# Edge-loop synchronisation reworked: fewer per-block semaphores between the PE, ScalarE, VectorE and GpSimd, with reordered steps and range additions one step later

A Trainium2 kernel in raw Bass, reviewed for correctness before it was run.

## The reference

~~~python
import numpy as np
import jax
import jax.numpy as jnp
def _softmax(x, axis=-1):
    return jax.nn.softmax(x, axis=axis)
def _gelu(x):
    return jax.nn.gelu(x, approximate=True)
def _silu(x):
    return jax.nn.silu(x)
def _sigmoid(x):
    return jax.nn.sigmoid(x)
def _layernorm(x, axis=-1, eps=1e-05):
    m = jnp.mean(x, axis=axis, keepdims=True)
    v = jnp.var(x, axis=axis, keepdims=True)
    return (x - m) / jnp.sqrt(v + eps)
def _scatter_add(tgt, idx, src, axis=0):
    return tgt.at[idx].add(src)
def _segment_sum(src, seg, n):
    return jax.ops.segment_sum(src, seg, n)
kernel_name = 'mk_gnn_resnorm_d1_gnn_r8_42d599'
def setup_inputs(seed: int=0):
    np.random.seed(seed)
    _w = jnp.asarray
    def _rec_inputs():
        import jax
        import jax.numpy as jnp
        _gk = jax.random.key(seed)
        x = -0.000202 + 1 * jax.random.normal(jax.random.fold_in(_gk, 1), (6250, 128), jnp.float32)
        src = jax.random.randint(jax.random.fold_in(_gk, 2), (100000,), 0, 6250, jnp.int32)
        dst = jnp.minimum((6250 * jax.random.uniform(jax.random.fold_in(_gk, 3), (100000,)) ** 2.0).astype(jnp.int32), 49999)
        _o = jnp.argsort(dst, stable=True)
        src = src[_o]
        dst = dst[_o]
        return (x, src, dst)
    x, src, dst = _rec_inputs()
    def _L0_gnn_setup():
        import jax, jax.numpy as jnp
        import numpy as np
        N_NODES = 6250
        N_EDGES = 100000
        NODE_DIM = 128
        HIDDEN = 256
        def _glorot(key, shape):
            fan_in, fan_out = (shape[0], shape[1])
            lim = np.sqrt(6.0 / (fan_in + fan_out)).astype(np.float32)
            return jax.random.uniform(key, shape, jnp.float32, -lim, lim)
        key = jax.random.key(seed)
        ks = jax.random.split(key, 12)
        node_features = jax.random.normal(ks[0], (N_NODES, NODE_DIM), jnp.float32)
        edge_index = jax.random.randint(ks[1], (2, N_EDGES), 0, N_NODES, jnp.int64)
        return {'node_features': node_features, 'edge_index': edge_index, 'Wm1': _glorot(ks[2], (2 * NODE_DIM, HIDDEN)), 'bm1': jnp.zeros((HIDDEN,), jnp.float32), 'Wm2': _glorot(ks[3], (HIDDEN, HIDDEN)), 'bm2': jnp.zeros((HIDDEN,), jnp.float32), 'Wm3': _glorot(ks[4], (HIDDEN, NODE_DIM)), 'bm3': jnp.zeros((NODE_DIM,), jnp.float32), 'Wn1': _glorot(ks[5], (2 * NODE_DIM, HIDDEN)), 'bn1': jnp.zeros((HIDDEN,), jnp.float32), 'Wn2': _glorot(ks[6], (HIDDEN, NODE_DIM)), 'bn2': jnp.zeros((NODE_DIM,), jnp.float32)}
    _L0_gnn_all = _L0_gnn_setup()
    _L0_gnn_in = {k: v for k, v in _L0_gnn_all.items() if k in ('Wm1', 'bm1', 'Wm2', 'bm2', 'Wm3', 'bm3', 'Wn1', 'bn1', 'Wn2', 'bn2')}
    del _L0_gnn_all
    return {'x': x, 'src': src, 'dst': dst, 'L0_gnn_Wm1': _L0_gnn_in['Wm1'], 'L0_gnn_bm1': _L0_gnn_in['bm1'], 'L0_gnn_Wm2': _L0_gnn_in['Wm2'], 'L0_gnn_bm2': _L0_gnn_in['bm2'], 'L0_gnn_Wm3': _L0_gnn_in['Wm3'], 'L0_gnn_bm3': _L0_gnn_in['bm3'], 'L0_gnn_Wn1': _L0_gnn_in['Wn1'], 'L0_gnn_bn1': _L0_gnn_in['bn1'], 'L0_gnn_Wn2': _L0_gnn_in['Wn2'], 'L0_gnn_bn2': _L0_gnn_in['bn2']}
def reference(x, src, dst, L0_gnn_Wm1, L0_gnn_bm1, L0_gnn_Wm2, L0_gnn_bm2, L0_gnn_Wm3, L0_gnn_bm3, L0_gnn_Wn1, L0_gnn_bn1, L0_gnn_Wn2, L0_gnn_bn2):
    import jax
    import jax.numpy as jnp
    def _L0_gnn_ref(node_features, edge_index, Wm1, bm1, Wm2, bm2, Wm3, bm3, Wn1, bn1, Wn2, bn2):
        import jax, jax.numpy as jnp
        import numpy as np
        N_NODES = 6250
        N_EDGES = 100000
        NODE_DIM = 128
        HIDDEN = 256
        def _glorot(key, shape):
            fan_in, fan_out = (shape[0], shape[1])
            lim = np.sqrt(6.0 / (fan_in + fan_out)).astype(np.float32)
            return jax.random.uniform(key, shape, jnp.float32, -lim, lim)
        num_nodes = node_features.shape[0]
        row, col = (edge_index[0], edge_index[1])
        msg_in = jnp.concatenate([node_features[row], node_features[col]], axis=-1)
        h = jax.nn.relu(msg_in @ Wm1 + bm1)
        h = jax.nn.relu(h @ Wm2 + bm2)
        messages = h @ Wm3 + bm3
        agg = jax.ops.segment_sum(messages, col, num_segments=num_nodes)
        count = jax.ops.segment_sum(jnp.ones((messages.shape[0],), messages.dtype), col, num_segments=num_nodes)
        agg = agg / jnp.clip(count, 1.0)[:, None]
        node_in = jnp.concatenate([node_features, agg], axis=-1)
        upd = jax.nn.relu(node_in @ Wn1 + bn1) @ Wn2 + bn2
        return node_features + upd
    edge_index = jnp.stack([src, dst])
    x = _layernorm(x + _L0_gnn_ref(x, edge_index, L0_gnn_Wm1, L0_gnn_bm1, L0_gnn_Wm2, L0_gnn_bm2, L0_gnn_Wm3, L0_gnn_bm3, L0_gnn_Wn1, L0_gnn_bn1, L0_gnn_Wn2, L0_gnn_bn2), axis=-1)
    return x
_drawn_inputs = setup_inputs
def setup_inputs(seed=0):
    import zlib
    import numpy as np
    out = dict(_drawn_inputs(seed))
    spreads = {'L0_gnn_bm1': (0.0, 0.79),
     'L0_gnn_bm2': (0.0, 0.382),
     'L0_gnn_bm3': (0.0, 0.382),
     'L0_gnn_bn1': (0.0, 0.1),
     'L0_gnn_bn2': (0.0, 0.1)}
    factors = {}
    for name, (base, spread) in spreads.items():
        noise = np.random.default_rng([zlib.crc32(name.encode()), seed]).standard_normal(out[name].shape)
        drawn = base * np.exp(spread * noise) if base else spread * noise
        out[name] = jnp.asarray(drawn.astype(out[name].dtype))
    for name, factor in factors.items():
        out[name] = (out[name] * factor).astype(out[name].dtype)
    return out
~~~

## The kernel before

This version passed the check below.

Parts that the change does not touch are left out, as marked.

~~~python
from contextlib import ExitStack
import numpy as np
import concourse.bass as bass
from concourse import mybir
F32 = mybir.dt.float32
F32R = mybir.dt.float32r
I32 = mybir.dt.int32
I16 = mybir.dt.int16
ALU = mybir.AluOpType
ACT = mybir.ActivationFunctionType
AX = mybir.AxisListType
P = 128
TB = 2
EB = TB * P
U = 4
R = 4
RB = 4
RC = 2
AHEAD = 2
BACK = 5
XB = 7
XA = 5
SPAN = 64
STRIDE = 96
QUARTER = 32
EPS = 1e-5
WHY = "worked out from nodes' numbers"
def gnn_layer(nc, x, src, dst, Wm1, bm1, Wm2, bm2, Wm3, bm3, Wn1, bn1, Wn2, bn2, out):
    N, D = x.shape
    (E,) = src.shape
    H = Wm1.shape[1]
    KH = H // P
    NW = -(-N // P)
    NLAST = N - (NW - 1) * P
    NBE = -(-E // EB)
    NB = -(-NBE // U) * U
    GR = 4
    BG = NB // GR
    NI = NB // U
    PAD_DST = NW * P - 1
    GW = 4
    NG = -(-NW // GW)
    HC = H + 2
    NFE = (NW * P - 1) // SPAN
# ... lines 45 to 47 left out
    a_table = nc.dram_tensor("a_table", [NW * P, H], F32, kind="Internal").ap()
    b_table = nc.dram_tensor("b_table", [(NW * P + SPAN) * 2, H], F32, kind="Internal").ap()
    rel_dram = nc.dram_tensor("rel_dram", [NB, EB], I16, kind="Internal").ap()
    mm_dram = nc.dram_tensor("mm_dram", [NB, 2], I32, kind="Internal").ap()
    with ExitStack() as ctx:
        def sb(name, shape, dt):
            return ctx.enter_context(nc.sbuf_tensor(name, shape, dt))
        def sem(name):
            return ctx.enter_context(nc.semaphore(name))
# ... lines 57 to 89 left out
        FAR = 2
        FURTHER = U
        WORK = 11910
        work = sb("work", [P, WORK], F32)
        bank = [ctx.enter_context(nc.psum_tensor(f"bank{i}", [P, 512], F32)) for i in range(4)]
        sums = ctx.enter_context(nc.psum_tensor("sums", [P, 1024], F32))
        bank += [sums[:, 0:512], sums[:, 512:1024]]
        bank += [ctx.enter_context(nc.psum_tensor(f"bank{i}", [P, 512], F32)) for i in range(6, 8)]
        SUM = 4
# ... lines 99 to 171 left out
        F_ROW, F_UPD = 5, 4
        F_HID = ((2, 3), (6, 7))
# ... lines 174 to 224 left out
        s_bz = sem("s_b_end_stored")
        s_zero = sem("s_agg_zeroed")
        s_g = [sem(f"s_gathered{k}") for k in range(R)]
        s_rc = [sem(f"s_rel_loaded{c}") for c in range(RC)]
        s_bw = [sem(f"s_b_win_loaded{c}") for c in range(RB)]
        s_bf = sem("s_b_far_loaded")
        s_ta = sem("s_a_transposed")
        s_ot = [sem(f"s_onehot_t_made{k}") for k in range(U)]
        s_otf = sem("s_far_onehot_t_made")
        s_ex = sem("s_expanded")
        s_exf = sem("s_far_expanded")
        s_h1h = sem("s_h1_hi")
        s_h1l = [sem(f"s_h1_lo{k}") for k in range(U)]
        s_w2 = sem("s_h2_product")
        s_bits = sem("s_banks_written")
        s_sz = sem("s_sum_bank_zeroed")
        s_h2h = sem("s_h2_hi")
        s_h2l = [sem(f"s_h2_lo{k}") for k in range(U)]
        s_ohm = sem("s_further_onehot_made")
        s_mask = sem("s_quarter_masks")
        s_wrap = sem("s_edges_wrapped")
        s_sg = sem("s_segments_summed")
        s_sgm = sem("s_further_segments_summed")
        s_add = sem("s_sums_added")
        s_fw = sem("s_wn2_loaded")
        s_xr = [sem(f"s_x_again_loaded{k}") for k in range(3)]
        s_f1 = sem("s_count_clamped")
        s_f2 = sem("s_count_inverted")
# ... lines 253 to 286 left out
        TWICE = (XA, XA + 3)
# ... lines 288 to 290 left out
        X_LAST = [NG - 1, NG - 2, NG - 3]
        assert x_groups(NG) == sorted(X_LAST) and all(g >= XB + x for x in range(NG - 3) for g in (XB + x,)
                                                      if x not in x_groups(g))
        X_ORDER = [k for k in range(NG - 3)] + X_LAST
# ... lines 295 to 298 left out
        BOTH = (NG - 4) // 3 * 3
# ... lines 300 to 318 left out
        def bodies(e, body):
            body(0)
            body(1)
            with nc.Fori(2, NI - 1, engines=bass.OrderedEngineSet([e.engine]), head_slot={e.engine: 0}) as i:
                body(i)
            body(NI - 1)
        def there(i, k):
            return not isinstance(i, int) or 0 <= U * i + k < NBE
        def steps(i, back=BACK):
            return range(U + back) if isinstance(i, int) and i == NI - 1 else range(U)
        def words_of(i, back=BACK):
            return -(-len(steps(i, back)) // U) * U
        def nth(i, k, each=1):
            return i * each + k // U * each + each
        def load_words(e, words, first, n, top):
            return nc.values_load_multi_w_load_instructions(
                words[0:1, bass.ds(first, n)], engines=[e.engine], min_val=0, max_val=top,
                skip_runtime_bounds_check_because=WHY)[1]
        def within(v, low, top):
            return nc.s_assert_within(v, low, top, skip_runtime_bounds_check_because=WHY)
        ACT_TOP = PAD_DST + 2**13 * NFE
        PE_TOP = NFE + 128 * (NW - 1) + 2**13
        DVE_TOP = 255 + 256 + 512 * NFE + 2**16 * (NW - 1) + 2**22
# ... lines 342 to 352 left out
        NPAIR = pair(NG - 1, (size(NG - 1) + 1) // 2 - 1)
        block = ctx.enter_context(nc.Block())
        @block.sync
        def _(sp):
            def load_x(g):
# ... lines 358 to 360 left out
                else:
                    sp.wait_ge(s_xz, 1)
                    sp.dma_start(f_x[0:NLAST, NW - 1, :], x[N - NLAST:N, :]).then_inc(s_x[g], 16)
            load_x(0)
            sp.dma_start(w_stage[:, 0:2 * H].rearrange("p (k h) -> p k h", k=2),
# ... lines 366 to 386 left out
            for t in range(TB):
                sp.dma_start(b2_bc[:, t, :], bm2.partition_broadcast(P)).then_inc(s_b2, 16)
            sp.dma_start(w3[:, :, :], Wm3.rearrange("(k p) d -> p k d", p=P)).then_inc(s_w3, 16)
            for k in range(2):
# ... lines 391 to 427 left out
            def body(i):
                first = load_words(sp, words_sp, i * U, U, PAD_DST)
                for k in range(U):
                    if there(i, k - RB):
                        sp.wait_ge(s_ex, i * U + (k - RB + (2 if k % 2 == 0 else 1)))
                    if k % 2 == 0:
                        sp.dma_start(rel[:, k // 2, :].rearrange("p (b e) -> p b e", b=2),
                                     rel_dram[bass.ds(i * U + k, 2), :].partition_broadcast(P)
                                     ).then_inc(s_rc[k // 2], 16)
                    if there(i, k):
                        if not isinstance(i, int) or i > 0:
                            sp.wait_ge(s_g[k % R], nth(i, k, 16 * TB))
                        sp.dma_start(b_win[:, k % RB, :].bitcast(F32),
                                     b_table[bass.ds(first[k] * 2, P), :]).then_inc(s_bw[k % RB], 16)
# ... lines 442 to 462 left out
        def _(pool):
# ... lines 464 to 468 left out
            pool.memset(edges_in[:, (2 * GR - 1) * EB:2 * GR * EB], 0).then_inc(s_pad, 1)
            pool.memset(f_x[:, NW - 1, :], 0.0).then_inc(s_xz, 1)
            pool.memset(ones2[:, :].bitcast(F32), 0.0).then_inc(s_zeros, 1)
            for rows in (b3_rows, bn2_rows):
                pool.memset(rows[:, :].bitcast(F32), 0.0).then_inc(s_zeros, 1)
            pool.wait_ge(s_zeros, 4)
            pool.memset(ones2[0:2, :].bitcast(F32), 1.0).then_inc(s_const, 1)
            pool.memset(h2_hi[:, :, :, H:HC].bitcast(F32), 1.0).then_inc(s_const, 1)
            pool.iota(node_half_i[:, :], pattern=[[P, NFE + 1]], base=0, channel_multiplier=1,
                      allow_small_or_imprecise_dtypes=True).then_inc(s_const, 1)
# ... lines 479 to 490 left out
            pool.memset(words_act[0:1, :], 0).then_inc(s_wz, 1)
            pool.memset(words_pe[0:1, :], 0).then_inc(s_wz, 1)
            pool.memset(words_dve[0:1, :], 0).then_inc(s_wz, 1)
            pool.memset(row_step[0:1, :], 2).then_inc(s_wz, 1)
            pool.memset(row_far[0:1, :], 0).then_inc(s_const, 1)
# ... lines 496 to 508 left out
            for k in range(2):
                pool.wait_ge(s_as[k], 16 * ((NG + 1 - k) // 2))
            pool.wait_ge(s_bs[2], 16 * b_uses(2, NG))
            pool.wait_ge(s_ec, GR)
            for b in range(NBE):
                if b >= R:
                    pool.wait_ge(s_ta, b - R + 1)
                for t in range(TB):
                    pool.indirect_dma_start(a_edge[:, b % R * TB + t, :], None, a_table,
                                            bass.IndirectOffsetOnAxis(ap=src_idx[:, b * TB + t:b * TB + t + 1],
                                                                      axis=0)
                                            ).then_inc(s_g[b % R], 16)
            pool.wait_ge(s_w2, NBE)
            for k in range(2):
                pool.memset(f_row[k].bitcast(F32), 0.0).then_inc(s_frz, 1)
        @block.scalar
        def _(act):
            act.wait_ge(s_w, 16)
            act.copy(wab[:, 0, :], w_stage[:, 0:2 * H]).then_inc(s_hi, 1)
            def edge_columns(n, col):
                for g in range(GR):
                    act.wait_ge(s_et, n * GR + g // 2 * 2 + 2)
                    act.copy(col[:, g * BG * TB:(g + 1) * BG * TB].rearrange("p (b t) -> p t b", t=TB),
                             bank[6 + g // 2][:, g % 2 * TB * BG:(g % 2 + 1) * TB * BG]
                             .rearrange("p (t b) -> p t b", t=TB)).then_inc(s_ec, 1)
            def b_hi(k):
                n = size(k)
# ... lines 536 to 552 left out
            for g in range(NG + 1):
                n = size(g)
                if n:
                    act.wait_ge(s_xt, g + 1)
                    if g >= XB:
                        act.wait_ge(s_hx, g - XB + 1)
                    act.copy(x_part(g, 0), in_pairs(bank[g % 2], n)).then_inc(s_xh, 1)
                if g == 3:
                    act.wait_ge(s_wn, 16)
                    act.copy(wna[:, 0, :], wn1[:, 0, :]).then_inc(s_hi, 1)
                if g == 4:
                    edge_columns(0, src_idx)
                if g == 5:
# ... lines 566 to 568 left out
                    act.wait_ge(s_rows, 16)
                    act.copy(rows_hi[0:2, :].bitcast(F32R), rows_in[0:2, :]).then_inc(s_hi, 1)
                    act.wait_ge(s_bn1, 16 * KH)
                if g == 7:
# ... lines 573 to 587 left out
            act.reg_mov(more, 1)
            def load_far(word):
                with act.If(word > 2**13 - 1):
                    with act.Fori(1, within(word >> 13, 1, NFE) + 1) as j:
                        act.wait_ge(s_exf, more)
                        act.reg_add(more, more, 1)
                        node = within((word & (2**13 - 1)) + j * SPAN, 0, NW * P)
                        act.dma_start(b_far[:, :].bitcast(F32), b_table[bass.ds(node * 2, P), :]
                                      ).then_inc(s_bf, 16)
            def body(i):
                if isinstance(i, int) and i == 0:
                    load_far(load_words(act, words_act, 0, 1, ACT_TOP)[0])
                far = load_words(act, flags_act, i, 1, NFE)[0]
                for k in steps(i):
                    if there(i, k - AHEAD - 1):
                        act.wait_ge(s_w2, i * U + (k - AHEAD))
                        act.activation(h2_hi[:, (k - AHEAD - 1) % U, :, 0:H],
                                       bank[H2[(k - AHEAD - 1) % U]][:, :].rearrange("p (t h) -> p t h", t=TB),
                                       ACT.Relu).then_inc(s_h2h, 1)
                    if there(i, k):
                        if there(i, k - U):
                            act.wait_ge(s_h2l[k % U], nth(i, k - U))
                        act.copy(bank[H2[k % U]][:, :], b2_bc[:, :, :].rearrange("p t h -> p (t h)")
                                 )
                        act.wait_ge(s_ex, i * U + (k + 1))
                        act.activation(h1[:, k % U, 0, :], bank[k % 2][:, :], ACT.Relu).then_inc(s_h1h, 1)
                    if there(i, k) and there(i, k + 1):
                        with act.If(far > 0):
                            load_far(load_words(act, words_act, i * U + (k + 1), 1, ACT_TOP)[0])
            bodies(act, body)
            def put_hx(g):
                for h in range(KH):
                    act.copy(bank[F_HID[g % 2][h]][:, 0:size(g) * P],
                             hx[h][:, g * GW * P:(g * GW + size(g)) * P]).then_inc(s_fse, 1)
            act.wait_ge(s_hxa, 2 * NG)
            act.wait_ge(s_fm, 1)
            put_hx(0)
            for g in range(NG + 4):
                n = size(g)
                if n:
# ... lines 628 to 630 left out
                    for h in range(KH):
                        act.copy(f_feat[:, g % 2, h, 0:n * P], bank[h][:, 0:n * P]).then_inc(s_fc, 1)
                    if g == 0:
                        act.wait_ge(s_frz, 2)
                    act.copy(f_row[g % 2][0:2, 0:n * P], bank[F_ROW][0:2, 0:n * P]).then_inc(s_fr, 1)
                n = size(g - 1)
                if n:
                    act.wait_ge(s_fh, g)
                    for h in range(KH):
                        act.activation(f_hid(g - 1, h), bank[F_HID[(g - 1) % 2][h]][:, 0:n * P],
                                       ACT.Relu).then_inc(s_fhr, 1)
                if size(g + 1):
                    if g >= 1:
# ... lines 644 to 646 left out
                if n and not by_dve(g - 4):
                    act.wait_ge(s_fnb, g - 3)
                    for w in range(n):
                        ins = act.activation(f_out(g - 4)[:, w, :], f_y(g - 4)[:, w * D:(w + 1) * D], ACT.Identity,
                                             bias=f_nb[:, k, w:w + 1], scale=f_rs[:, k, w:w + 1])
                    ins.then_inc(s_fo, 1)
                n = size(g - 3)
                if n:
# ... lines 655 to 657 left out
        def _(dve):
# ... lines 659 to 721 left out
            def copy_wc():
# ... lines 723 to 725 left out
                dve.wait_ge(s_b3, 1)
                dve.tensor_tensor(wc_lo, bank[1][:, :], wc_hi.bitcast(F32), ALU.subtract).then_inc(s_wcc, 1)
                dve.tensor_copy(b3_hi[0:2, :].bitcast(F32R), bank[0][0:2, H:2 * H]).then_inc(s_b3, 1)
                dve.wait_ge(s_b3, 2)
# ... lines 730 to 739 left out
            def ranges_and_spans():
                dve.wait_ge(s_row, 16)
                dve.tensor_single_scalar(row_quarter[0:1, :], lowest, 5, ALU.arith_shift_right).then_inc(s_rw, 1)
                dve.tensor_copy(words_sp[0:1, :], lowest).then_inc(s_rw, 1)
                dve.tensor_tensor(far, highest, lowest, ALU.subtract).then_inc(s_rw, 1)
                dve.wait_ge(s_rw, 3)
                dve.tensor_scalar(row_third[0:1, :], row_quarter[0:1, :], 171.0, None, ALU.mult).then_inc(s_rw, 1)
# ... lines 747 to 750 left out
            def first_words():
# ... lines 752 to 759 left out
                dve.tensor_single_scalar(row_more[0:1, :], row_more[0:1, :], 7, ALU.arith_shift_right
                                         ).then_inc(s_wz, 1)
                dve.tensor_tensor(row_step[0:1, 0:NBE - 1], row_start[0:1, 1:NBE], row_start[0:1, 0:NBE - 1],
                                  ALU.subtract).then_inc(s_wz, 1)
            def whole_words():
                dve.wait_ge(s_wz, 6)
                at_pe, at_dve = words_pe[0:1, BACK + 1:BACK + 1 + NB], words_dve[0:1, BACK:BACK + NB]
                dve.tensor_scalar(row_cross[0:1, :], row_more[0:1, :], 1.0, None, ALU.min).then_inc(s_wz, 1)
                dve.scalar_tensor_tensor(at_pe, row_more[0:1, :], 128.0, at_pe, ALU.mult, ALU.add).then_inc(s_wz, 1)
                dve.scalar_tensor_tensor(at_dve, row_more[0:1, :], float(2**16), row_start[0:1, :],
                                         ALU.mult, ALU.add).then_inc(s_wz, 1)
                dve.wait_ge(s_wz, 9)
                dve.scalar_tensor_tensor(row_end[0:1, :], row_step[0:1, :], 0.0, row_cross[0:1, :],
                                         ALU.not_equal, ALU.max).then_inc(s_wz, 1)
                dve.tensor_tensor(words_pe[0:1, 0:NB], words_pe[0:1, 0:NB], far, ALU.add).then_inc(s_wz, 1)
                dve.scalar_tensor_tensor(words_dve[0:1, 0:NB], row_far[0:1, 1:1 + NB], 512.0,
                                         words_dve[0:1, 0:NB], ALU.mult, ALU.add).then_inc(s_wz, 1)
                dve.wait_ge(s_wz, 12)
                dve.tensor_tensor(row_half[0:1, :], row_end[0:1, :], row_cross[0:1, :], ALU.is_gt).then_inc(s_wz, 1)
                dve.scalar_tensor_tensor(at_dve, row_end[0:1, :], 256.0, at_dve, ALU.mult, ALU.add
                                         ).then_inc(s_wz, 1)
                dve.scalar_tensor_tensor(at_pe, row_end[0:1, :], float(2**13), at_pe, ALU.mult, ALU.add
                                         ).then_inc(s_rw, 1)
                dve.wait_ge(s_wz, 14)
                at_next = words_dve[0:1, BACK + 1:BACK + 1 + NB]
                dve.scalar_tensor_tensor(at_next, row_half[0:1, :], float(2**22), at_next, ALU.mult, ALU.add
                                         ).then_inc(s_rw, 1)
            def flags_of_bodies():
                dve.tensor_reduce(flags_act[0:1, :], row_far[0:1, 1:1 + NB].rearrange("p (b u) -> p b u", u=U), AX.X,
                                  ALU.max).then_inc(s_fl, 1)
            for g in range(NG + 1):
                if g == 2:
# ... lines 792 to 829 left out
                for k in b_groups(g):
                    n = size(k)
                    for q in range((n + 1) // 2):
# ... lines 833 to 835 left out
                        dve.tensor_tensor(rows[:, :, 1, :],
                                          bank[4 + q][:, 0:m * H].rearrange("p (w h) -> p w h", h=H),
                                          rows[:, :, 0, :].bitcast(F32), ALU.subtract).then_inc(s_bl, 1)
            copy_w3_t()
            half_nodes()
# ... lines 841 to 861 left out
            def make_onehot_t(i, k):
# ... lines 863 to 866 left out
                if isinstance(i, int) and U * i + k < U:
                    dve.wait_ge(s_g[k % R], nth(i, k, 16 * TB))
                dve.tensor_scalar(onehot_t[:, k % 2, :], rel[:, k // 2 % RC, at:at + EB],
                                  node_half[:, 0:1], None, ALU.is_equal).then_inc(s_ot[k % U], 1)
            def make_far_onehot_t(k, j):
# ... lines 872 to 874 left out
                dve.tensor_scalar(onehot_t[:, FAR, :], rel[:, k // 2 % RC, at:at + EB],
                                  node_half[:, bass.ds(j, 1)], None, ALU.is_equal).then_inc(s_otf, 1)
            def far_onehots_t(k, word):
                with dve.Fori(1, within((word >> 9) & 127, 1, NFE) + 1) as j:
                    make_far_onehot_t(k, j)
            def make_onehot(slot, i, k, w):
                return dve.scalar_tensor_tensor(
                    onehot[:, slot, :, :], iota16[:, :, :], first_node[:, bass.ds(w, 1)],
                    dst_col[:, bass.ds(i * (U * TB) + k * TB, TB)].unsqueeze(2).to_broadcast([P, TB, P]),
                    ALU.add, ALU.is_equal)
            def make_further_onehot(i, k, j):
                dve.wait_ge(s_sgm, more)
                dve.reg_add(more, more, 1)
                make_onehot(FURTHER, i, k, j).then_inc(s_ohm, 1)
            def bank_at(which):
                return sums[:, bass.ds(within(dve.snap(which), 0, 512), HC)]
            def half_of(which, start, j, half):
# ... lines 892 to 895 left out
            def add_half(in_agg, at, mask):
                return dve.scalar_tensor_tensor(in_agg, at, mask, in_agg, ALU.mult, ALU.add)
            def end_range(i, k, word):
                start = word & 255
                dve.reg_mov(left, start)
                first = half_of(own, start, 0, 0)
                dve.wait_ge(s_sg, i * U + (k + 1))
                dve.wait_ge(s_add, added)
                add_half(*first)
                further = (word >> 16) & 63
                with dve.If(further > 0):
                    add_half(*half_of(own, start, 0, 1)).then_inc(s_add, 1)
                    dve.reg_add(added, added, 1)
                    with dve.Fori(1, within(further, 1, NW - 1) + 1) as j:
                        make_further_onehot(i, k, j)
                        halves = [half_of(other, start, j, half) for half in range(2)]
                        dve.wait_ge(s_sgm, more)
                        dve.wait_ge(s_add, added)
                        add_half(*halves[0])
                        add_half(*halves[1]).then_inc(s_add, 1)
                        dve.reg_add(added, added, 1)
                dve.reg_mov(swap, own)
                dve.reg_mov(own, other)
                dve.reg_mov(other, swap)
            def end_second_half():
                add_half(*half_of(other, within(dve.snap(left), 0, 255), 0, 1)).then_inc(s_add, 1)
                dve.reg_add(added, added, 1)
            dve.nop().then_inc(s_add, 1)
            def body(i):
                words = load_words(dve, words_dve, i * U, words_of(i, BACK + 1), DVE_TOP)
                if isinstance(i, int) and i == 0:
                    make_onehot_t(0, 0)
                    make_onehot_t(0, 1)
                    word = load_words(dve, words_act, 0, 1, ACT_TOP)[0]
                    with dve.If(word > 2**13 - 1):
                        with dve.Fori(1, within(word >> 13, 1, NFE) + 1) as j:
                            make_far_onehot_t(0, j)
                for k in steps(i, BACK + 1):
                    word = words[k]
                    if there(i, k - AHEAD - 1):
                        j = (k - AHEAD - 1) % U
                        make_onehot(j, i, k - AHEAD - 1, 0)
                        dve.wait_ge(s_h2h, i * U + (k - AHEAD))
                        dve.scalar_tensor_tensor(h2_lo[:, j, :, :],
                                                 bank[H2[j]][:, :].rearrange("p (t h) -> p t h", t=TB),
                                                 0.0, h2_hi[:, j, :, 0:H].bitcast(F32),
                                                 ALU.max, ALU.subtract).then_inc(s_h2l[j], 1)
                    if there(i, k):
                        dve.wait_ge(s_h1h, i * U + (k + 1))
                        dve.scalar_tensor_tensor(h1[:, k % U, 1, :], bank[k % 2][:, :], 0.0,
                                                 h1[:, k % U, 0, :].bitcast(F32), ALU.max, ALU.subtract
                                                 ).then_inc(s_h1l[k % U], 1)
                        if there(i, k + 2):
                            make_onehot_t(i, k + 2)
                    with dve.If(word > 2**8 - 1):
                        if there(i, k - BACK - 1):
                            with dve.If(word > 2**22 - 1):
                                end_second_half()
                        if there(i, k - BACK):
                            with dve.If((word & 2**8) > 0):
                                end_range(i, k - BACK, word)
                        if there(i, k) and there(i, k + 1):
                            with dve.If((word & (127 * 2**9)) > 0):
                                far_onehots_t(k + 1, word)
            bodies(dve, body)
            dve.wait_ge(s_add, added)
            agg3 = agg[:, :].rearrange("p (w c) -> p w c", c=HC)
            def reciprocal_counts(g):
                n, k = size(g), g % 2
                dve.tensor_scalar(f_cnt[:, k, 0:n], agg3[:, g * GW:g * GW + n, H:H + 1]
                                  .rearrange("p w o -> p (w o)"), 1.0, None, ALU.max).then_inc(s_f1, 1)
                dve.wait_ge(s_f1, g + 1)
                dve.reciprocal(f_rec[:, k, 0:n], f_cnt[:, k, 0:n]).then_inc(s_f2, 1)
# ... lines 969 to 976 left out
            for g in range(NG + 4):
# ... lines 978 to 1003 left out
                if n:
                    for h in range(KH):
# ... lines 1006 to 1008 left out
                        dve.tensor_tensor(f_feat_lo[:, k, h, 0:n * P], bank[h][:, 0:n * P],
                                          f_feat[:, k, h, 0:n * P].bitcast(F32), ALU.subtract).then_inc(s_flo, 1)
                n, k = size(g - 4), (g - 4) % 2
                if n:
# ... lines 1013 to 1017 left out
                    if by_dve(g - 4):
                        dve.wait_ge(s_fnb, g - 3)
                        for w in range(n):
                            ins = dve.tensor_scalar(f_out(g - 4)[:, w, :], f_y(g - 4)[:, w * D:(w + 1) * D],
                                                    f_rs[:, k, w:w + 1], f_nb[:, k, w:w + 1], ALU.mult, ALU.add)
                        ins.then_inc(s_fo, 1)
        @block.tensor
        def _(pe):
            pe.wait_ge(s_const, 1)
            def edge_transposes(n):
                for g in range(GR):
                    for t in range(TB):
                        rows = edges_f[0:BG, GR + g, :] if n == 0 else rel_win[0:BG, g, :]
                        at = (g % 2 * TB + t) * BG
                        ins = pe.transpose(bank[6 + g // 2][:, at:at + BG], rows[:, t * P:(t + 1) * P],
                                           ident[0:BG, 0:BG])
                    ins.then_inc(s_et, 1)
            def products(to, k, q, c):
                m = min(size(k) - 2 * q, 2)
# ... lines 1037 to 1042 left out
            def x_product(k):
# ... lines 1044 to 1048 left out
                for h in range(KH):
                    for n_, (xp, a) in enumerate(((0, 0), (0, 1), (1, 0))):
                        ins = pe.matmul(in_pairs(bank[x_banks(k)[h]], n), wna[:, a, h * P:(h + 1) * P], x_part(k, xp),
                                        start=(n_ == 0), stop=(n_ == 2))
                ins.then_inc(s_hx, 1)
            for g in range(NG + 1):
                if g == 4:
# ... lines 1056 to 1062 left out
                if n:
# ... lines 1064 to 1066 left out
                    for j in range(n):
                        ins = pe.transpose(bank[k][:, j * P:(j + 1) * P], f_x[:, g * GW + j, :], ident[:, :])
                    ins.then_inc(s_xt, 1)
                if g < NG:
                    for k in x_groups(g)[0:1]:
# ... lines 1072 to 1094 left out
                if g == NG:
                    pe.wait_ge(s_w3, 48)
                    for c in range(KH):
                        ins = pe.transpose(bank[0][:, c * P:(c + 1) * P], w3[:, c, :], ident[:, :])
                    ins.then_inc(s_w3t, 1)
                    x_product(X_LAST[0])
                    pe.wait_ge(s_ac, NPAIR)
# ... lines 1102 to 1133 left out
            def expand(rows, hot, k):
# ... lines 1135 to 1137 left out
                return ins
            def expand_far(k):
                pe.reg_add(far_e, far_e, 1)
                pe.wait_ge(s_otf, far_e)
                pe.reg_add(far_b, far_b, 16)
                pe.wait_ge(s_bf, far_b)
                expand(b_far[:, :], onehot_t[:, FAR, :], k).then_inc(s_exf, 1)
            def bank_at(which):
                return sums[:, bass.ds(within(pe.snap(which), 0, 512), 512)]
            def first_sum(to, slot, k, start):
                return pe.matmul(to[:, 0:HC], onehot[:, slot, 0, :], h2_hi[:, k % U, 0, :], start=start,
                                 stop=False, skip_group_check=True)
            def other_sums(to, slot, k):
                pe.matmul(to[:, 0:H], onehot[:, slot, 0, :], h2_lo[:, k % U, 0, :], start=False, stop=False,
                          skip_group_check=True)
                pe.matmul(to[:, 0:HC], onehot[:, slot, 1, :], h2_hi[:, k % U, 1, :], start=False, stop=False,
                          skip_group_check=True)
                return pe.matmul(to[:, 0:H], onehot[:, slot, 1, :], h2_lo[:, k % U, 1, :], start=False, stop=True,
                                 skip_group_check=True)
            def sum_further(k):
                pe.reg_add(more, more, 1)
                pe.reg_add(ended, ended, 1)
                pe.wait_ge(s_ohm, more)
                first_sum(bank_at(other), FURTHER, k, True)
                other_sums(bank_at(other), FURTHER, k).then_inc(s_sgm, 1)
            def begin_range(k):
                pe.wait_ge(s_add, ended)
                pe.reg_add(ended, ended, 1)
                pe.reg_mov(own, other)
                pe.reg_sub(other, both, own)
                first_sum(bank_at(own), k % U, k, True)
            def body(i):
                words = load_words(pe, words_pe, i * U, words_of(i, BACK + 1), PE_TOP)
                for k in steps(i, BACK + 1):
                    word = words[k]
                    if there(i, k):
                        pe.wait_ge(s_ot[k % U], nth(i, k))
                        for t in range(TB):
                            for h in range(KH):
                                ins = pe.matmul(bank[k % 2][:, h * EB + t * P:h * EB + (t + 1) * P],
                                                a_edge[:, k % R * TB + t, h * P:(h + 1) * P], ident[:, :],
                                                start=(t == 0 and h == 0), stop=False, is_transpose=True,
                                                skip_group_check=True)
                        ins.then_inc(s_ta, 1)
                    with pe.If((word & (2**13 - 1)) > 0):
                        if there(i, k - BACK - 1):
                            further = (word >> 7) & 63
                            with pe.If(further > 0):
                                with pe.Fori(1, within(further, 1, NW - 1) + 1):
                                    sum_further(k - BACK - 1)
                                pe.reg_add(settled, ended, 1)
                                pe.wait_ge(s_add, settled)
                        if there(i, k):
                            spans = word & 127
                            with pe.If(spans > 0):
                                with pe.Fori(1, within(spans, 1, NFE) + 1):
                                    expand_far(k)
                    if there(i, k):
                        expand(b_win[:, k % RB, :], onehot_t[:, k % 2, :], k).then_inc(s_ex, 1)
                    if there(i, k - BACK):
                        if isinstance(i, int) and U * i + k == BACK:
                            pe.wait_ge(s_sz, 1)
                        pe.wait_ge(s_h2l[(k - BACK) % U], nth(i, k - BACK))
                        if there(i, k - BACK - 1):
                            with pe.If(word > 2**13 - 1):
                                begin_range(k - BACK)
                            with pe.If(word < 2**13):
                                first_sum(bank_at(own), (k - BACK) % U, k - BACK, False)
                        else:
                            first_sum(bank_at(own), (k - BACK) % U, k - BACK, False)
                        other_sums(bank_at(own), (k - BACK) % U, k - BACK).then_inc(s_sg, 1)
                    if there(i, k - AHEAD):
                        j = (k - AHEAD) % U
                        pe.wait_ge(s_h1l[j], nth(i, k - AHEAD))
                        for t in range(TB):
                            to = bank[H2[j]][:, t * H:(t + 1) * H]
                            for a, b in ((0, 0), (0, 1), (1, 0)):
                                for h in range(KH):
                                    ins = pe.matmul(to, h1[:, j, a, h * EB + t * P:h * EB + (t + 1) * P],
                                                    w2[:, b, h, :], start=False, stop=(a == 1 and h == KH - 1),
                                                    skip_group_check=True)
                        ins.then_inc(s_w2, 1)
            bodies(pe, body)
            pe.wait_ge(s_fw, 16)
            for g in range(NG + 2):
                n, k = size(g), g % 2
                if n:
                    if g >= 1:
                        pe.wait_ge(s_flo, 2 * g)
                        pe.wait_ge(s_fr, g)
                    for w in range(n):
# ... lines 1229 to 1231 left out
                        ins = pe.transpose(by_nodes(bank[F_ROW][0:2, :], g, w), f_mean[:, k, w, H:HC], ident[:, :])
                    ins.then_inc(s_fmt, 1)
                j = 1 - k
                n = size(g - 1) * P
                if n:
# ... lines 1237 to 1239 left out
                    for h in range(KH):
# ... lines 1241 to 1243 left out
                        for c in range(KH):
                            for n_, (a, feat) in enumerate(((0, f_feat), (1, f_feat), (0, f_feat_lo))):
                                ins = pe.matmul(to, wc[:, a, c, h * P:(h + 1) * P], feat[:, j, c, 0:n], start=False,
                                                stop=(c == KH - 1 and n_ == 2), skip_group_check=True)
                    ins.then_inc(s_fh, 1)
                n = size(g - 2)
                if n:
# ... lines 1251 to 1256 left out
                    for w in range(n):
                        for h in range(KH):
                            ins = pe.matmul(bank[F_UPD][:, w * D:(w + 1) * D], f_hid(g - 2, h)[:, w * P:(w + 1) * P],
                                            wn2[:, h, :], start=False, stop=(h == KH - 1), skip_group_check=True)
                    ins.then_inc(s_fu, 1)
_INS = ["x", "src", "dst"] + ["L0_gnn_" + n for n in
                              ("Wm1", "bm1", "Wm2", "bm2", "Wm3", "bm3", "Wn1", "bn1", "Wn2", "bn2")]
def kernel(**inputs):
# ... lines 1265 to 1269 left out
    for name in _INS:
        a = np.ascontiguousarray(inputs[name])
        arrays[f"in_{name}"] = a
        args.append(nc.dram_tensor(f"in_{name}", a.shape, mybir.dt.from_np(a.dtype), kind="ExternalInput").ap())
    shape = inputs["x"].shape
    args.append(nc.dram_tensor("out_0", shape, F32, kind="ExternalOutput").ap())
# ... lines 1276 to 1279 left out
~~~

## The change

The edge loop should spend fewer semaphore updates and waits per block. `s_ta` is dropped, and `s_w2` and `s_sg` are kept only for the last blocks, where no later `s_ex` exists to stand in for them. Elsewhere the expand of step k, which the PE issues after all of step k-1, proves that the earlier products and sums are done. To make that hold, ScalarE and VectorE handle h1 of block k before h2 of block k-3, VectorE adds a finished range one step later, and the PE sums further windows after its expand.

~~~diff
--- before.py
+++ after.py
@@ -17,8 +17,9 @@
 RB = 4
 RC = 2
 AHEAD = 2
 BACK = 5
+LAG = AHEAD + 1
 XB = 7
 XA = 5
 SPAN = 64
 STRIDE = 96
@@ -227,24 +228,23 @@
         s_g = [sem(f"s_gathered{k}") for k in range(R)]
         s_rc = [sem(f"s_rel_loaded{c}") for c in range(RC)]
         s_bw = [sem(f"s_b_win_loaded{c}") for c in range(RB)]
         s_bf = sem("s_b_far_loaded")
-        s_ta = sem("s_a_transposed")
         s_ot = [sem(f"s_onehot_t_made{k}") for k in range(U)]
         s_otf = sem("s_far_onehot_t_made")
         s_ex = sem("s_expanded")
         s_exf = sem("s_far_expanded")
         s_h1h = sem("s_h1_hi")
         s_h1l = [sem(f"s_h1_lo{k}") for k in range(U)]
-        s_w2 = sem("s_h2_product")
+        s_w2 = sem("s_last_h2_product")
         s_bits = sem("s_banks_written")
         s_sz = sem("s_sum_bank_zeroed")
         s_h2h = sem("s_h2_hi")
         s_h2l = [sem(f"s_h2_lo{k}") for k in range(U)]
         s_ohm = sem("s_further_onehot_made")
         s_mask = sem("s_quarter_masks")
         s_wrap = sem("s_edges_wrapped")
-        s_sg = sem("s_segments_summed")
+        s_sg = sem("s_last_segments_summed")
         s_sgm = sem("s_further_segments_summed")
         s_add = sem("s_sums_added")
         s_fw = sem("s_wn2_loaded")
         s_xr = [sem(f"s_x_again_loaded{k}") for k in range(3)]
@@ -323,8 +323,12 @@
                 body(i)
             body(NI - 1)
         def there(i, k):
             return not isinstance(i, int) or 0 <= U * i + k < NBE
+        def among_last(i, k, n):
+            return isinstance(i, int) and U * i + k >= NBE - n
+        def nth_last(i, k, n):
+            return U * i + k - (NBE - n) + 1
         def steps(i, back=BACK):
             return range(U + back) if isinstance(i, int) and i == NI - 1 else range(U)
         def words_of(i, back=BACK):
             return -(-len(steps(i, back)) // U) * U
@@ -511,15 +515,15 @@
             pool.wait_ge(s_bs[2], 16 * b_uses(2, NG))
             pool.wait_ge(s_ec, GR)
             for b in range(NBE):
                 if b >= R:
-                    pool.wait_ge(s_ta, b - R + 1)
+                    pool.wait_ge(s_ex, b - R + 1)
                 for t in range(TB):
                     pool.indirect_dma_start(a_edge[:, b % R * TB + t, :], None, a_table,
                                             bass.IndirectOffsetOnAxis(ap=src_idx[:, b * TB + t:b * TB + t + 1],
                                                                       axis=0)
                                             ).then_inc(s_g[b % R], 16)
-            pool.wait_ge(s_w2, NBE)
+            pool.wait_ge(s_w2, LAG)
             for k in range(2):
                 pool.memset(f_row[k].bitcast(F32), 0.0).then_inc(s_frz, 1)
         @block.scalar
         def _(act):
@@ -593,25 +597,30 @@
                         act.reg_add(more, more, 1)
                         node = within((word & (2**13 - 1)) + j * SPAN, 0, NW * P)
                         act.dma_start(b_far[:, :].bitcast(F32), b_table[bass.ds(node * 2, P), :]
                                       ).then_inc(s_bf, 16)
+            def put_b2(k):
+                act.copy(bank[H2[k % U]][:, :], b2_bc[:, :, :].rearrange("p t h -> p (t h)"))
             def body(i):
                 if isinstance(i, int) and i == 0:
                     load_far(load_words(act, words_act, 0, 1, ACT_TOP)[0])
                 far = load_words(act, flags_act, i, 1, NFE)[0]
                 for k in steps(i):
-                    if there(i, k - AHEAD - 1):
-                        act.wait_ge(s_w2, i * U + (k - AHEAD))
-                        act.activation(h2_hi[:, (k - AHEAD - 1) % U, :, 0:H],
-                                       bank[H2[(k - AHEAD - 1) % U]][:, :].rearrange("p (t h) -> p t h", t=TB),
-                                       ACT.Relu).then_inc(s_h2h, 1)
                     if there(i, k):
+                        if isinstance(i, int) and U * i + k < LAG:
+                            put_b2(k)
+                        act.wait_ge(s_ex, i * U + (k + 1))
+                        act.activation(h1[:, k % U, 0, :], bank[k % 2][:, :], ACT.Relu).then_inc(s_h1h, 1)
                         if there(i, k - U):
                             act.wait_ge(s_h2l[k % U], nth(i, k - U))
-                        act.copy(bank[H2[k % U]][:, :], b2_bc[:, :, :].rearrange("p t h -> p (t h)")
-                                 )
-                        act.wait_ge(s_ex, i * U + (k + 1))
-                        act.activation(h1[:, k % U, 0, :], bank[k % 2][:, :], ACT.Relu).then_inc(s_h1h, 1)
+                        if not isinstance(i, int) or U * i + k >= LAG:
+                            put_b2(k)
+                    if there(i, k - LAG):
+                        if among_last(i, k - LAG, LAG):
+                            act.wait_ge(s_w2, nth_last(i, k - LAG, LAG))
+                        act.activation(h2_hi[:, (k - LAG) % U, :, 0:H],
+                                       bank[H2[(k - LAG) % U]][:, :].rearrange("p (t h) -> p t h", t=TB),
+                                       ACT.Relu).then_inc(s_h2h, 1)
                     if there(i, k) and there(i, k + 1):
                         with act.If(far > 0):
                             load_far(load_words(act, words_act, i * U + (k + 1), 1, ACT_TOP)[0])
             bodies(act, body)
@@ -762,9 +771,9 @@
                 dve.tensor_tensor(row_step[0:1, 0:NBE - 1], row_start[0:1, 1:NBE], row_start[0:1, 0:NBE - 1],
                                   ALU.subtract).then_inc(s_wz, 1)
             def whole_words():
                 dve.wait_ge(s_wz, 6)
-                at_pe, at_dve = words_pe[0:1, BACK + 1:BACK + 1 + NB], words_dve[0:1, BACK:BACK + NB]
+                at_pe, at_dve = words_pe[0:1, BACK + 1:BACK + 1 + NB], words_dve[0:1, BACK + 1:BACK + 1 + NB]
                 dve.tensor_scalar(row_cross[0:1, :], row_more[0:1, :], 1.0, None, ALU.min).then_inc(s_wz, 1)
                 dve.scalar_tensor_tensor(at_pe, row_more[0:1, :], 128.0, at_pe, ALU.mult, ALU.add).then_inc(s_wz, 1)
                 dve.scalar_tensor_tensor(at_dve, row_more[0:1, :], float(2**16), row_start[0:1, :],
                                          ALU.mult, ALU.add).then_inc(s_wz, 1)
@@ -780,9 +789,9 @@
                                          ).then_inc(s_wz, 1)
                 dve.scalar_tensor_tensor(at_pe, row_end[0:1, :], float(2**13), at_pe, ALU.mult, ALU.add
                                          ).then_inc(s_rw, 1)
                 dve.wait_ge(s_wz, 14)
-                at_next = words_dve[0:1, BACK + 1:BACK + 1 + NB]
+                at_next = words_dve[0:1, BACK + 2:BACK + 2 + NB]
                 dve.scalar_tensor_tensor(at_next, row_half[0:1, :], float(2**22), at_next, ALU.mult, ALU.add
                                          ).then_inc(s_rw, 1)
             def flags_of_bodies():
                 dve.tensor_reduce(flags_act[0:1, :], row_far[0:1, 1:1 + NB].rearrange("p (b u) -> p b u", u=U), AX.X,
@@ -898,9 +907,10 @@
             def end_range(i, k, word):
                 start = word & 255
                 dve.reg_mov(left, start)
                 first = half_of(own, start, 0, 0)
-                dve.wait_ge(s_sg, i * U + (k + 1))
+                if among_last(i, k, BACK + 1):
+                    dve.wait_ge(s_sg, nth_last(i, k, BACK + 1))
                 dve.wait_ge(s_add, added)
                 add_half(*first)
                 further = (word >> 16) & 63
                 with dve.If(further > 0):
@@ -921,40 +931,40 @@
                 add_half(*half_of(other, within(dve.snap(left), 0, 255), 0, 1)).then_inc(s_add, 1)
                 dve.reg_add(added, added, 1)
             dve.nop().then_inc(s_add, 1)
             def body(i):
-                words = load_words(dve, words_dve, i * U, words_of(i, BACK + 1), DVE_TOP)
+                words = load_words(dve, words_dve, i * U, words_of(i, BACK + 2), DVE_TOP)
                 if isinstance(i, int) and i == 0:
                     make_onehot_t(0, 0)
                     make_onehot_t(0, 1)
                     word = load_words(dve, words_act, 0, 1, ACT_TOP)[0]
                     with dve.If(word > 2**13 - 1):
                         with dve.Fori(1, within(word >> 13, 1, NFE) + 1) as j:
                             make_far_onehot_t(0, j)
-                for k in steps(i, BACK + 1):
+                for k in steps(i, BACK + 2):
                     word = words[k]
-                    if there(i, k - AHEAD - 1):
-                        j = (k - AHEAD - 1) % U
-                        make_onehot(j, i, k - AHEAD - 1, 0)
-                        dve.wait_ge(s_h2h, i * U + (k - AHEAD))
-                        dve.scalar_tensor_tensor(h2_lo[:, j, :, :],
-                                                 bank[H2[j]][:, :].rearrange("p (t h) -> p t h", t=TB),
-                                                 0.0, h2_hi[:, j, :, 0:H].bitcast(F32),
-                                                 ALU.max, ALU.subtract).then_inc(s_h2l[j], 1)
                     if there(i, k):
                         dve.wait_ge(s_h1h, i * U + (k + 1))
                         dve.scalar_tensor_tensor(h1[:, k % U, 1, :], bank[k % 2][:, :], 0.0,
                                                  h1[:, k % U, 0, :].bitcast(F32), ALU.max, ALU.subtract
                                                  ).then_inc(s_h1l[k % U], 1)
                         if there(i, k + 2):
                             make_onehot_t(i, k + 2)
+                    if there(i, k - LAG):
+                        j = (k - LAG) % U
+                        make_onehot(j, i, k - LAG, 0)
+                        dve.wait_ge(s_h2h, i * U + (k - LAG + 1))
+                        dve.scalar_tensor_tensor(h2_lo[:, j, :, :],
+                                                 bank[H2[j]][:, :].rearrange("p (t h) -> p t h", t=TB),
+                                                 0.0, h2_hi[:, j, :, 0:H].bitcast(F32),
+                                                 ALU.max, ALU.subtract).then_inc(s_h2l[j], 1)
                     with dve.If(word > 2**8 - 1):
-                        if there(i, k - BACK - 1):
+                        if there(i, k - BACK - 2):
                             with dve.If(word > 2**22 - 1):
                                 end_second_half()
-                        if there(i, k - BACK):
+                        if there(i, k - BACK - 1):
                             with dve.If((word & 2**8) > 0):
-                                end_range(i, k - BACK, word)
+                                end_range(i, k - BACK - 1, word)
                         if there(i, k) and there(i, k + 1):
                             with dve.If((word & (127 * 2**9)) > 0):
                                 far_onehots_t(k + 1, word)
             bodies(dve, body)
@@ -1159,8 +1169,15 @@
                 pe.reg_add(ended, ended, 1)
                 pe.wait_ge(s_ohm, more)
                 first_sum(bank_at(other), FURTHER, k, True)
                 other_sums(bank_at(other), FURTHER, k).then_inc(s_sgm, 1)
+            def sum_all_further(k, word):
+                further = (word >> 7) & 63
+                with pe.If(further > 0):
+                    with pe.Fori(1, within(further, 1, NW - 1) + 1):
+                        sum_further(k)
+                    pe.reg_add(settled, ended, 1)
+                    pe.wait_ge(s_add, settled)
             def begin_range(k):
                 pe.wait_ge(s_add, ended)
                 pe.reg_add(ended, ended, 1)
                 pe.reg_mov(own, other)
@@ -1177,36 +1194,30 @@
                                 ins = pe.matmul(bank[k % 2][:, h * EB + t * P:h * EB + (t + 1) * P],
                                                 a_edge[:, k % R * TB + t, h * P:(h + 1) * P], ident[:, :],
                                                 start=(t == 0 and h == 0), stop=False, is_transpose=True,
                                                 skip_group_check=True)
-                        ins.then_inc(s_ta, 1)
-                    with pe.If((word & (2**13 - 1)) > 0):
-                        if there(i, k - BACK - 1):
-                            further = (word >> 7) & 63
-                            with pe.If(further > 0):
-                                with pe.Fori(1, within(further, 1, NW - 1) + 1):
-                                    sum_further(k - BACK - 1)
-                                pe.reg_add(settled, ended, 1)
-                                pe.wait_ge(s_add, settled)
-                        if there(i, k):
-                            spans = word & 127
-                            with pe.If(spans > 0):
-                                with pe.Fori(1, within(spans, 1, NFE) + 1):
-                                    expand_far(k)
-                    if there(i, k):
+                        spans = word & 127
+                        with pe.If(spans > 0):
+                            with pe.Fori(1, within(spans, 1, NFE) + 1):
+                                expand_far(k)
                         expand(b_win[:, k % RB, :], onehot_t[:, k % 2, :], k).then_inc(s_ex, 1)
                     if there(i, k - BACK):
                         if isinstance(i, int) and U * i + k == BACK:
                             pe.wait_ge(s_sz, 1)
                         pe.wait_ge(s_h2l[(k - BACK) % U], nth(i, k - BACK))
                         if there(i, k - BACK - 1):
                             with pe.If(word > 2**13 - 1):
+                                sum_all_further(k - BACK - 1, word)
                                 begin_range(k - BACK)
                             with pe.If(word < 2**13):
                                 first_sum(bank_at(own), (k - BACK) % U, k - BACK, False)
                         else:
                             first_sum(bank_at(own), (k - BACK) % U, k - BACK, False)
-                        other_sums(bank_at(own), (k - BACK) % U, k - BACK).then_inc(s_sg, 1)
+                        ins = other_sums(bank_at(own), (k - BACK) % U, k - BACK)
+                        if among_last(i, k - BACK, BACK + 1):
+                            ins.then_inc(s_sg, 1)
+                    elif there(i, k - BACK - 1):
+                        sum_all_further(k - BACK - 1, word)
                     if there(i, k - AHEAD):
                         j = (k - AHEAD) % U
                         pe.wait_ge(s_h1l[j], nth(i, k - AHEAD))
                         for t in range(TB):
@@ -1215,9 +1226,10 @@
                                 for h in range(KH):
                                     ins = pe.matmul(to, h1[:, j, a, h * EB + t * P:h * EB + (t + 1) * P],
                                                     w2[:, b, h, :], start=False, stop=(a == 1 and h == KH - 1),
                                                     skip_group_check=True)
-                        ins.then_inc(s_w2, 1)
+                        if among_last(i, k - AHEAD, LAG):
+                            ins.then_inc(s_w2, 1)
             bodies(pe, body)
             pe.wait_ge(s_fw, 16)
             for g in range(NG + 2):
                 n, k = size(g), g % 2
~~~

## The check

The check is the build for the chip, then a run in the instruction-level simulator with its race detector on. The run must end, and the outputs must be finite and agree with the reference within bounds. The ways it can end:

A. it passes
B. a data race: two accesses to the same memory (SBUF, PSUM or DRAM) that nothing orders, a PSUM bank conflict among them
C. a semaphore race: a wait that different increments can meet, or an increment or clear that is not ordered with a wait and can change what the wait sees
D. deadlock or hang: instructions wait on each other for ever, whether the build finds the cycle, the simulator stops, or the run times out
E. NaN or inf turns up in an output or on the way
F. wrong values: finite, but they differ from the reference by more than the check allows
G. a read of memory that was never written or still holds another tile's data, or an access out of bounds
H. the build refuses the kernel: no space, an operand or instruction that the hardware rules do not allow, or a check of the builder such as low-precision accumulation
I. the chip stops the program with an error

## The review, before the run

Sizes: NBE = 391, NB = 392, NI = 98 and LAG = 3. The last body has i = 97 and starts at block 388. "Step k" below is a global block number.

**h2 product to ScalarE (`s_w2` thinned).** ScalarE reads the h2 bank of block k-3 in step k, after `act.wait_ge(s_ex, i * U + (k + 1))`. The PE issues W2(k-3) in step k-1, before expand(k), so the order holds. Blocks 388 to 390 are read in steps 391 to 393, which have no expand. They wait for `s_w2` at 1, 2 and 3. The PE gives exactly three increments, in steps 390 to 392, all inside the static last body. GpSimd's `pool.wait_ge(s_w2, LAG)` matches that total.

**b2 into the h2 banks.** This place deserves the least trust. For k >= 3, `put_b2(k)` now follows the increment of `s_h1h`, so `s_h1l` no longer proves that the bias is in the bank before W2(k).
- The replacement chain is put_b2(k), then h2_hi(k-3) on ScalarE, `s_h2h`, h2_lo(k-3) on VectorE, and `s_h2l`. The PE waits for that `s_h2l` in step k+2 (`k - BACK` is block k-3), ahead of W2(k) in the same step.
- Blocks 0 to 2 have no block k-3, and they keep the early `put_b2`.
- The bank's previous reader, h2_lo(k-4), is still covered by the `s_h2l` wait.

**Sums to VectorE (`s_sg` thinned).** `end_range` of block k-6 runs in step k, after the wait on `s_h1h(k)`. That implies `s_ex(k)`, and so sum(k-6) from PE step k-1. Blocks 385 to 390 wait for `s_sg` at 1 to 6, and the PE increments six times, all in the last body. Blocks 382 to 384 are ended in steps 388 to 390, which still wait on `s_h1h`.

**Slots.**
- h1[k%4] was read by W2(k-4) in PE step k-2, before `s_ex(k)`.
- h2_hi and h2_lo of block k-3 replace block k-7, whose further sums are in PE step k-1, also before `s_ex(k)`.
- onehot(k-3) is written after `s_h1h(k)`. In steps 392 and 393 the previous `s_h2h` wait, through `s_w2`, covers sums 385 and 386.
- bank[k%2] and onehot_t keep their order, because `make_onehot_t(i, k + 2)` still follows h1_lo(k).
- a_edge: expand follows the transposes on the PE, so `s_ex` is a valid, later substitute for `s_ta`.

**Deadlock.** In step k the PE may wait in `sum_all_further` for VectorE's `end_range(k-6)`, also in step k. VectorE needs `s_h1h(k)` and `s_h2h(k-3)`. Of the PE's work, both depend only on expand(k), now issued earlier, and on W2(k-3) of step k-1. `begin_range` needs a second half added at the latest in VectorE step k, ahead of `far_onehots_t`. The far loop for k+1 therefore meets a PE that can reach step k+1. In the tail, further sums of block 390 take the `elif` in step 396, and if it has none, its second half is added in step 397, inside `steps(i, BACK + 2)`.

**Word layout.** End and start now sit at index b+6 and half at b+7. The writes reach index 398. The old last load already took 12 words from 388, so the row holds at least 400. `words_of` still gives 12. The field sum stays below 2^24. `row_more > 0` forces `row_end = 1`, so placing further sums under `word > 2**13 - 1` loses none.

**PSUM banks and numerics.** The two sum banks still alternate under `s_add`, and `end_second_half` still precedes the next `end_range`. Formulas, summation order and the start flags do not change.

**Not shown.** The code after SP's loop could hold a wait on an old count, or rely on `s_h1h` covering b2's last read. No shown line suggests it.

Chances: A 88%, B 4%, C 1%, D 3%, E 0.5%, F 1.5%, G 0.5%, H 1%, I 0.5%.

Forecast: A.

## The result

The version passed the check. It also gave the right result on a Trainium2 chip.

## Which parts matter

Each of these was run through the same check:

- the change without its part at lines 521 to 766 (from `pool.wait_ge(s_w2, NBE)`) of the kernel before: deadlocked ("DeadlockException: Deadlock detected! / simulate(): machine quiescent with 20 timeline(s) still parked — deadlock: /   core 0 I-10693: parked on SemWait { wait: SyncWait { sync_type: semaphore, id: 184, ant_name: Some("s_expanded"), wait_mode: sem_ge_reg, wait_value: None, wait_reg: Some("SP_tmp_271") }, receive_overhead_ns: 0 }")

## Why

The version passed the check and gave the right result on a Trainium2 chip. Apart from the last blocks and the bias chain below, the order rests on one fact. The PE issues `expand(...).then_inc(s_ex, 1)` of step k after everything in step k-1, so `s_ex` at k+1 also vouches for W2(k-3) and the sums of block k-6.

**Thinned `s_w2`.** ScalarE waits `act.wait_ge(s_ex, i * U + (k + 1))` in step k before it reads the h2 bank of block k-3. W2(k-3) stands in PE step k-1, before expand(k). Blocks 388 to 390 are read in steps 391 to 393, which have no expand. There `nth_last` gives 1, 2, 3, against three increments in PE steps 390 to 392. GpSimd's `pool.wait_ge(s_w2, LAG)` asks for the same 3.

**What the run with a part left out decides.** Lines 521 to 766 hold GpSimd's wait, ScalarE's reordered body and the `at_dve` shift. Without them ScalarE keeps `act.wait_ge(s_w2, i * U + (k - AHEAD))`.
- In step 3 that wait asks for 1, and it stands ahead of the step's `s_h1h` increment. The PE's first `s_w2` increment is in step 390.
- VectorE waits in step 3 for `s_h1h` at 4, ahead of `make_onehot_t(i, k + 2)` for block 5.
- The PE needs that one-hot at the head of step 5, so `s_ex` cannot pass 5.
- SP's first register-valued wait, at i = 2 and k = 0, asks for 8 + (0 - 4 + 2) = 6.

This agrees with the report: SP parked on `s_expanded` with `sem_ge_reg`. The register's value is not printed. GpSimd's old wait for 391 could never be met either, with three increments. So thinning a producer required its consumers to change with it.

**`put_b2`.** From block 3 on it follows the `s_h1h` increment, so `s_h1l` no longer covers it. The chain is put_b2(k), h2_hi(k-3), `s_h2h`, h2_lo(k-3), `s_h2l`. The PE's `pe.wait_ge(s_h2l[(k - BACK) % U], nth(i, k - BACK))` in step k+2 stands ahead of W2(k). Blocks 0 to 2 have no such predecessor and keep the early copy. With `AHEAD` in place of `LAG` as that threshold, block 2's bias and W2(2) would be unordered (not run).

**Further sums.** VectorE now waits for `s_h1h(k)` ahead of `end_range(i, k - BACK - 1, word)`. The old PE order put the further sums, which wait for `s_ohm` from that `end_range`, ahead of expand(k). Keeping that order would close a cycle wherever a range that ends before block 385 has further windows: PE on `s_ohm`, VectorE on `s_h1h`, ScalarE on `s_ex` (not run). `sum_all_further` after the expand breaks it.

**`s_sg`.** Blocks 385 to 390 give six increments, all in the static last body. They meet waits for 1 to 6. Earlier ranges rely on `s_h1h(k)`.

**Word layout.** End and start move to `BACK + 1`, half to `BACK + 2`, in step with `k - BACK - 1` and `k - BACK - 2`. One index alone would fire an addition on the wrong trip (not run alone; the deadlock hid it).

Not settled: which edits inside the left-out part were needed singly, and whether the change saves time.

## On a chip

A simulator pass leaves open whether the thinned `s_ex` proof holds on silicon; it needs the PE's matmuls to complete in program order, which the Trainium skill's "TensorE: Matmul & The Clock Gate" states. The chip run shown gave the right result, which supports this for these inputs; the speed, and other inputs, are shown by nothing.

## The review in hindsight

The forecast of A was right. The deciding steps were the counts at the tail, three `s_w2` increments against waits of 1 to 3 and six `s_sg` increments against waits of 1 to 6, and the chain that replaces `s_h1l` for the bias: "The PE waits for that `s_h2l` in step k+2".

The review also gave the reason the PE's further sums do not hang: of the PE's work, what VectorE waits for depends "only on expand(k), now issued earlier, and on W2(k-3) of step k-1". It checked the exceptions as well: blocks 0 to 2 for the early `put_b2`, steps 392 and 393 for the one-hot slots, and the `elif` for block 390.

The place it trusted least, `put_b2`, is not tested on its own by any run. The run with a part left out shows a different dependence, between thinned increments and old absolute waits. The review covered the same pairing by matching each new wait with its increments. No real flaw was found.

## What to carry to other kernels

When increments are kept only for the last trips, recount every wait on that semaphore on every engine: an old wait for a running total can ask for more than is ever given, as GpSimd's would, or stand ahead of the work that leads to the first increment, as ScalarE's does by the code of the run with a part left out. When a later increment of an in-order engine stands in for an earlier one, place both in that engine's code order, and treat separately the first trips, which lack a predecessor, and the last, which lack a successor. When an operation moves behind the signal that used to cover it, name the new wait that orders it before its consumer.
